# A change to a kernel

A Trainium2 kernel in raw Bass. Each change is traced through the code before it is run; then its result is given, and at the end why.

## The inputs

From the reference program:

~~~python
kernel_name = 'mk_prb_d1_jaxref_r4_65530d'
_drawn_inputs = setup_inputs
def setup_inputs(seed: int=0):
    np.random.seed(seed)
    _w = jnp.asarray
    def _L0_attn_setup():
        import jax, jax.numpy as jnp
        import numpy as np
        B, S, D_MODEL, N_HEADS = (2, 512, 512, 16)
        HEAD_DIM = D_MODEL // N_HEADS
        ROPE_BASE = 10000.0
        def _rope_cos_sin(seq_len, head_dim, dtype):
            inv_freq = 1.0 / ROPE_BASE ** (jnp.arange(0, head_dim, 2, dtype=jnp.float32) / head_dim)
            t = jnp.arange(seq_len, dtype=jnp.float32)
            freqs = jnp.outer(t, inv_freq)
            emb = jnp.concatenate([freqs, freqs], axis=-1)
            return (jnp.cos(emb).astype(dtype), jnp.sin(emb).astype(dtype))
        def _rotate_half(x):
            half = x.shape[-1] // 2
            return jnp.concatenate([-x[..., half:], x[..., :half]], axis=-1)
        def _apply_rope(q, k):
            cos, sin = _rope_cos_sin(q.shape[2], q.shape[3], q.dtype)
            cos = cos[None, None]
            sin = sin[None, None]
            q = q * cos + _rotate_half(q) * sin
            k = k * cos + _rotate_half(k) * sin
            return (q, k)
        key = jax.random.key(seed)
        kx, kq, kk, kv, ko = jax.random.split(key, 5)
        s = 1.0 / np.sqrt(D_MODEL)
        return {'x': jax.random.normal(kx, (B, S, D_MODEL), dtype=jnp.float32), 'Wq': jax.random.normal(kq, (D_MODEL, D_MODEL), dtype=jnp.float32) * s, 'Wk': jax.random.normal(kk, (D_MODEL, D_MODEL), dtype=jnp.float32) * s, 'Wv': jax.random.normal(kv, (D_MODEL, D_MODEL), dtype=jnp.float32) * s, 'Wo': jax.random.normal(ko, (D_MODEL, D_MODEL), dtype=jnp.float32) * s}
    _L0_attn_in = _L0_attn_setup()
    def _L0_ffn_setup():
        import jax, jax.numpy as jnp
        import numpy as np
        NUM_EXPERTS_PER_TOK = 2
        key = jax.random.key(seed)
        k1, k2, k3, k4 = jax.random.split(key, 4)
        B, S, D, O, E = (4, 512, 512, 512, 8)
        x = jax.random.normal(k1, (B, S, D), dtype=jnp.float32)
        gate_w = jax.random.normal(k2, (E, D), dtype=jnp.float32) * (1.0 / np.sqrt(D))
        expert_w = jax.random.normal(k3, (E, O, D), dtype=jnp.float32) * (1.0 / np.sqrt(D))
        expert_b = jax.random.normal(k4, (E, O), dtype=jnp.float32) * 0.01
        return {'x': x, 'gate_w': gate_w, 'expert_w': expert_w, 'expert_b': expert_b}
    _L0_ffn_in = _L0_ffn_setup()
    _d = {'L0_attn_x': _L0_attn_in['x'], 'L0_attn_Wq': _L0_attn_in['Wq'], 'L0_attn_Wk': _L0_attn_in['Wk'], 'L0_attn_Wv': _L0_attn_in['Wv'], 'L0_attn_Wo': _L0_attn_in['Wo'], 'L0_ffn_gate_w': _L0_ffn_in['gate_w'], 'L0_ffn_expert_w': _L0_ffn_in['expert_w'], 'L0_ffn_expert_b': _L0_ffn_in['expert_b']}
    _x0 = _d['L0_attn_x']
    _d['L0_attn_x'] = jax.random.normal(jax.random.fold_in(jax.random.key(seed), 1), (8, 512, 512), dtype=_x0.dtype)
    del _x0
    return _d
def setup_inputs(seed=0):
    import zlib
    import numpy as np
    out = dict(_drawn_inputs(seed))
    spreads = {}
    factors = {'L0_ffn_expert_b': 8.0}
    for name, (base, spread) in spreads.items():
        noise = np.random.default_rng([zlib.crc32(name.encode()), seed]).standard_normal(out[name].shape)
        drawn = base * np.exp(spread * noise) if base else spread * noise
        out[name] = jnp.asarray(drawn.astype(out[name].dtype))
    for name, factor in factors.items():
        out[name] = (out[name] * factor).astype(out[name].dtype)
    return out
~~~

## The kernel

This version passes the check below. Parts that the changes do not touch are left out, as marked.

~~~python
import numpy as np
import concourse.bass as bass
from concourse import mybir
F32 = mybir.dt.float32
F16 = mybir.dt.float16
BF16 = mybir.dt.bfloat16
I32 = mybir.dt.int32
ALU = mybir.AluOpType
ACT = mybir.ActivationFunctionType
AX = mybir.AxisListType
P = 128
EXP_ONE = 1 << 23
EPS = 1e-5
LOG_X = 11
LOG_W = 14
LOG_V = 20
MASKED = -3.0e38
class Steps:
    def __init__(self, engine, sem):
        self.engine, self.sem, self.n, self.before = engine, sem, 0, 0
    def link(self, ins, wait=None):
        self.n += 1
        ins.then_inc(self.sem, 1)
        (wait or type(self.engine).wait_ge)(self.engine, self.sem, self.before + self.n)
    def enter(self, per_turn):
        self.outside, self.per_turn = self.n, per_turn
    def turn(self, i):
        self.n, self.before = 0, self.outside + i * self.per_turn
    def leave(self, turns):
        assert self.n == self.per_turn, (self.n, self.per_turn)
        self.n, self.before = self.outside + turns * self.per_turn, 0
def moe_attention_layer(nc, x, w_all, gate, bias, trig, small, out):
    B, S, D = x.shape
    NM = w_all.shape[0]
    E = gate.shape[2]
    NQ = NM - E
    C = D // P
    J = S // P
    T = B * S
    NT = T // P
    NTILE = -(-(2 * NT + E - 1) // 4) * 4
    NCOL = E * NT + 8
    HG = 4
    G = D // P
    HD = P // HG
    N = B * G
# ... lines 47 to 49 left out
    xn_rows = nc.dram_tensor("xn_rows", (T, 2 * D), F16, kind="Internal").ap()
    slot_table = nc.dram_tensor("slot_table", (P * NCOL, 1), I32, kind="Internal").ap()
    qk_rows = nc.dram_tensor("qk_rows", (2, 2, P, 2, S), F16, kind="Internal").ap()
    y_rows = nc.dram_tensor("y_rows", (NTILE * P, D), F32, kind="Internal").ap()
    place = [nc.sbuf_base + 127 & ~127]
    def at(name, shape, dtype, offset=None):
        size = int(np.prod(shape[1:])) * (2 if dtype in (F16, BF16) else 4)
        o = place[0] if offset is None else offset
        t = nc.alloc_sbuf_tensor_at(name, shape, dtype, offset=o)
        place[0] = o + (size + 31 & ~31)
        return t
# ... lines 61 to 142 left out
    trig_sb = at("trig_sb", [P, 2, S], F32)
    plain = [at(f"plain_{n}", [P, S], F32) for n in "qk"]
    turned = [at(f"turned_{n}", [P, S], F32) for n in "qk"]
    qk_hl = [at(f"{n}_hl", [P, 2, S], F16) for n in "qk"]
    v_sb = [at(f"v_sb{u}", [P, J, P], F32) for u in range(2)]
    p_sb = [at(f"p_sb{u}", [P, 2, S], F32) for u in range(2)]
# ... lines 149 to 157 left out
    psum = nc.alloc_psum_tensor("psum", [P, 8, 512], F32)
    banks = [psum[:, i, :] for i in range(8)]
    def s_banks(u):
        return psum[:, BANK_S + 2 * u:BANK_S + 2 * u + 2, :]
    def half(bank):
        return banks[bank].bitcast(F16)
    def sem(name):
        return nc.alloc_semaphore(name)
# ... lines 166 to 186 left out
    v_summed, v_read, factors_done = sem("v_summed"), sem("v_read"), sem("factors_done")
    scores_done, shift_done, exp_done, pt_turned = (sem(n) for n in ("scores_done", "shift_done", "exp_done", "pt_turned"))
    pt_copied = [sem(f"pt_copied{u}") for u in range(2)]
    rden_done, pv_done, o_read, o_hi, o_lo = (sem(n) for n in ("rden_done", "pv_done", "o_read", "o_hi", "o_lo"))
    wo_done, wo_read, sum_done = (sem(n) for n in ("wo_done", "wo_read", "sum_done"))
# ... lines 192 to 195 left out
    BANK_XT, BANK_GATE, BANK_RANK = 0, 4, 6
    def scale_ops(dve, own, m, at=None):
        own.link(dve.tensor_scalar(expo[:, m].bitcast(F32), amax_all[:, m if at is None else at], 2.0 ** -60, None, ALU.max))
        own.link(dve.tensor_scalar(expo[:, m], expo[:, m], 0x7F800000, None, ALU.bitwise_and))
        own.link(dve.tensor_scalar(up[:, m], expo[:, m], -1.0, float((254 + LOG_W) * EXP_ONE), ALU.mult, ALU.add))
        return dve.tensor_scalar(down[:, m], expo[:, m], float(-(LOG_W + LOG_X) * EXP_ONE), None, ALU.add)
    def wait_apart(engine, on, value):
        engine.wait_ge(on, value)
        engine.sem_inc(waited_apart, 1)
    def fresh(engine, value):
        r = engine.alloc_register()
        engine.reg_mov(r, value)
        return engine.snap(r, min_val=1, max_val=B - 2)
    GM = NM
    BANK_S, BANK_PT, BANK_MISC = 0, 4, 6
    BANK_Q, BANK_O = BANK_MISC, BANK_MISC + 1
    UNITS = 2 * J
    PT_FILLS = 13
    FILL_R = 2
    def fill(n, a):
        return PT_FILLS * n + a - 3
    def fills(k):
        return {7: (0, 1), 0: (3,), 1: (4,), 2: (5,), 3: (6,), 4: (7, 8), 5: (9, 10), 6: (11, 12)}[k]
    BY_ACT = (1, FILL_R, 6, 8, 10, 12)
    def pt_bank(g, a):
        return (PT_FILLS * g + a - 3) % 2
    def fills_up_to(bank, b, g, a):
        return b * (G * PT_FILLS // 2) + (PT_FILLS * g + a - 3 - bank) // 2 + 1
    def two_on(b, g):
        if g + 2 < G:
            return b, g + 2
        return None if isinstance(b, int) and b == B - 1 else (b + 1, g + 2 - G)
    def part(k, a):
        i, pair = k // 2, k % 2
        n = i + 1
        if len(fills(k)) == 1:
            return ([(2 * pair + h, j, (h * n + j) * P) for h in range(2) for j in range(n)],
                    lambda bank: bank[:, 0:2 * n * P].rearrange("p (h j t) -> p h j t", h=2, j=n),
                    pT[:, 2 * pair:2 * pair + 2, 0:n, i * P:(i + 1) * P])
        h = 2 * pair + fills(k).index(a)
        return ([(h, j, j * P) for j in range(n)],
                lambda bank: bank[:, 0:n * P].rearrange("p (j t) -> p j t", j=n),
                pT[:, h, 0:n, i * P:(i + 1) * P])
    block = nc.Block()
    with block:
        @block.sync
        def _(sp):
            sp.dma_start(small_sb[:], small).then_inc(const_in, 16)
            sp.dma_start(gate_f[:], gate).then_inc(gate_in, 16)
            def load(b, u, first=False):
                if not first:
                    sp.wait_ge(xn_done, b - 1)
                sp.dma_start(x_in[u][:], x_v[bass.ds(b, 1)].rearrange("b p j d -> p (b j) d")).then_inc(x_loaded[u], 16)
                if not first:
                    sp.wait_ge(w_lo_done, b)
                sp.dma_start(w_in[u][:], w_all[bass.ds(b, 1)].rearrange("b p c d -> p (b c) d")).then_inc(w_loaded[u], 16)
            def store(b, u):
                sp.wait_ge(x_hi_done, b + 1)
                sp.wait_ge(x_lo_done, b + 1)
                sp.dma_start(xn_rows[bass.ds(b * S, S), :].rearrange("(j p) c -> p j c", p=P),
                             x_hl[u][:].rearrange("p j h d -> p j (h d)")).then_inc(xn_stored[u], 16)
# ... lines 257 to 280 left out
            def store_y(s, u):
                sp.wait_ge(y_scaled, s + 1)
                sp.dma_start(y_rows[bass.ds(s * P, P), :], y_sb[u][:]).then_inc(y_stored[u], 16)
# ... lines 284 to 290 left out
            sp.wait_ge(y_done, NTILE)
            def store_qk(what, b, g, first=False):
                n, u = G * b + g, g % 2
                wait_apart(sp, qk_lo, 2 * n + what + 1)
                if not first:
                    wait_apart(sp, (q_stacked, k_stacked)[what][u], 16 * 4 * (b * (G // 2) + g // 2))
                sp.dma_start(qk_rows[u, what], qk_hl[what][:]).then_inc(qk_stored[what], 16)
            def stack(what, b, g, first=False):
                stacks, done, order = ((q_stack, q_stacked, (0, 1, 0, 1)), (k_stack, k_stacked, (0, 0, 1, 1)))[what]
                n, u = G * b + g, g % 2
                wait_apart(sp, qk_stored[what], 16 * (n + 1))
                if not first:
                    wait_apart(sp, scores_done, UNITS * (n - 1))
                for place_no, half_no in enumerate(order):
                    sp.dma_start(stacks[u][place_no * HD:(place_no + 1) * HD, :, :],
                                 qk_rows[u, what].rearrange("(h p) f s -> f p h s", p=HD)[half_no]).then_inc(done[u], 16)
            def load_x(w, u):
                sp.dma_start(sum_sb[u][:], x_t[bass.ds(w, 1)].rearrange("w p d -> p (w d)")).then_inc(x_again[u], 16)
            def store_out(w, u, stores=None):
                sp.wait_ge(sum_done, w + 1)
                sp.dma_start(out_t[bass.ds(w, 1)].rearrange("w p d -> p (w d)"), sum_sb[u][:]).then_inc(out_stored[u], 16)
                if stores is not None:
                    wait_apart(sp, out_stored[u], 16 * stores)
                    load_x(w + 2, u)
            def attention_step(b, g, sums=True):
                ahead = two_on(b, g)
                if ahead:
                    for what in range(2):
                        store_qk(what, *ahead)
                if sums:
                    store_out(J * (b - 1) + g, g % 2, J // 2 * (b - 1) + g // 2 + 1)
                if ahead:
                    for what in range(2):
                        stack(what, *ahead)
# ... lines 325 to 343 left out
        def _(pool):
# ... lines 345 to 358 left out
            for u in range(2):
                last = pool.iota(token_no[u][:], [[P, J]], base=u * S, channel_multiplier=1)
                own.link(last) if u == 0 else last.then_inc(consts_made, 1)
            pool.wait_ge(amax_done, 1)
            pool.partition_all_reduce(amax_all[:, GM:GM + 1], amax[:, GM:GM + 1], P, bass.bass_isa.ReduceOp.max)\
                .then_inc(amax_everywhere, 1)
            def split(b, u):
                wait_apart(pool, amax_done, b + 2)
                pool.partition_all_reduce(amax_all[:, u:u + 1], amax[:, u:u + 1], P, bass.bass_isa.ReduceOp.max)\
                    .then_inc(amax_everywhere, 1)
                pool.wait_ge(x_hi_done, b + 1)
                pool.tensor_tensor(x_hl[u][:, :, 1, :], x_n[:], x_hl[u][:, :, 0, :], ALU.subtract).then_inc(x_lo_done, 1)
            def scatter(b, u, half_b):
                wait_apart(pool, target_done, b + 1)
                for j in range(J):
                    for k in range(2):
                        pool.indirect_dma_start(slot_table, bass.IndirectOffsetOnAxis(ap=target[u][:, k, j:j + 1], axis=0),
                                                token_no[u][:, j:j + 1], None).then_inc(scattered[u], 16)
                wait_apart(pool, scattered[u], 16 * 2 * J * (half_b + 1))
                own.link(pool.tensor_scalar(token_no[u][:], token_no[u][:], float(2 * S), None, ALU.add))
# ... lines 379 to 397 left out
            pool.wait_ge(w_lo_done, NM + 1)
            def gather(s, u, turn, first=False):
                col = pool.value_load(exp_col[0:1, 1, bass.ds(s, 1)], min_val=0, max_val=NCOL - 1)
                if not first:
                    pool.wait_ge(gathered[u], 16 * turn)
                    pool.wait_ge(xg_turned, s - 3)
                own.link(pool.tensor_copy(idx[u][:], tok_of[:, bass.ds(col, 1)]), wait_apart)
                pool.indirect_dma_start(x_g[u][:], None, xn_rows, bass.IndirectOffsetOnAxis(ap=idx[u][:], axis=0))\
                    .then_inc(gathered[u], 16)
# ... lines 407 to 414 left out
            def rope(what, n):
                w = 2 * n + what
                pool.wait_ge(qk_rotated, w + 1)
                own.link(pool.tensor_tensor(turned[what][:], turned[what][:], trig_sb[:, 1, :], ALU.mult))
                pool.tensor_tensor(plain[what][:], plain[what][:], turned[what][:], ALU.add).then_inc(qk_roped, 1)
            def low_qk(what, n):
                pool.wait_ge(qk_hi, 2 * n + what + 1)
                pool.tensor_tensor(qk_hl[what][:, 1, :], plain[what][:], qk_hl[what][:, 0, :], ALU.subtract).then_inc(qk_lo, 1)
            def low_o(n, u, g):
                pool.wait_ge(o_hi, n + 1)
                pool.tensor_tensor(o_hl[u][:, g, 1, :], o_sb[:], o_hl[u][:, g, 0, :], ALU.subtract).then_inc(o_lo, 1)
            def gather_y(w, u, first=False):
                if not first:
                    pool.wait_ge(sum_done, w - 1)
                own.link(pool.tensor_copy(idx_y[u][:], slots[:, :, bass.ds(w, 1)].rearrange("p k w -> p (k w)")), wait_apart)
                for k in range(2):
                    pool.indirect_dma_start(y_in[u][:, k, :], None, y_rows, bass.IndirectOffsetOnAxis(ap=idx_y[u][:, k:k + 1], axis=0))\
                        .then_inc(y_back[u], 16)
            def attention_step(b, u, g, prev=True, sums=True):
                n, ahead = G * b + g, two_on(b, g)
                if ahead:
                    rope(0, n + 2)
                if prev:
                    low_o(n - 1, u if g else 1 - u, (g - 1) % G)
                if ahead:
                    low_qk(0, n + 2)
                    rope(1, n + 2)
                    low_qk(1, n + 2)
                if sums:
                    gather_y(J * (b - 1) + g + 2, g % 2)
# ... lines 445 to 452 left out
            for g in range(G):
                attention_step(0, 0, g, prev=g > 0, sums=False)
            for w in range(2):
                gather_y(w, w, True)
# ... lines 457 to 469 left out
        def _(act):
            act.wait_ge(scale_done, 1)
            act.activation(gate_hl[:, :, 0:E], gate_f[:], ACT.Identity, scale=up[:, GM:GM + 1].bitcast(F32)).then_inc(w_hi_done, 1)
            def batch(b, u, half_b, first=False):
                act.wait_ge(var_done, b + 1)
                act.activation(std[:], var_eps[:], ACT.Sqrt).then_inc(std_done, 1)
                act.wait_ge(xn_done, b + 1)
                if not first:
                    act.wait_ge(xn_stored[u], 16 * half_b)
                    act.wait_ge(xt_done, J * (b - 1))
# ... lines 480 to 495 left out
            for m in range(E, NM):
                act.wait_ge(scale_done, m + 2)
                act.activation(w_att[:, m - E, 0, :, :], wq_in[m % 2][:], ACT.Identity,
                               scale=up[:, m:m + 1].bitcast(F32)).then_inc(w_hi_done, 1)
            def copy_xgT(s, u, first=False):
                act.wait_ge(xg_turned, s + 1)
                if not first:
                    act.wait_ge(y_done, s - 1)
                act.activation(x_gT[u][:], half(u).rearrange("p (c t) -> p c t", t=P), ACT.Copy).then_inc(xgT_copied, 1)
# ... lines 505 to 507 left out
            with act.Fori(1, NTILE // 2) as i:
                for u in range(2):
                    copy_xgT(2 * i + u, u)
            def high_qk(what, n, first=False):
                act.wait_ge(qk_roped, 2 * n + what + 1)
                if not first:
                    act.wait_ge(qk_stored[what], 16 * n)
                act.activation(qk_hl[what][:, 0, :], plain[what][:], ACT.Copy).then_inc(qk_hi, 1)
            def take_v(n, g, prev):
                act.wait_ge(v_summed, n + 1)
                if prev:
                    act.wait_ge(pv_done, n - 1)
                act.activation(v_sb[g % 2][:], banks[BANK_O][:].rearrange("p (j d) -> p j d", j=J), ACT.Copy,
                               scale=2.0 ** -LOG_V).then_inc(v_read, 1)
            def exps(b, g, k, free=True):
                n, i, pair = G * b + g, k // 2, k % 2
                W = (i + 1) * P
                act.wait_ge(shift_done, UNITS * n + k + 1)
                if free:
                    act.wait_ge(pt_turned, (fill(n, fills(k - 2)[-1]) if k >= 2 else fill(n, fills(7)[-1]) if k == 1
                                            else fill(n - 1, fills(6)[-1])) + 1)
                for h in range(2):
                    last = act.activation(p_sb[k % 2][:, h, 0:W], banks[BANK_S + 2 * (k % 2) + h][:, 0:W], ACT.Exp,
                                          bias=shift[:, k % 2, h:h + 1], scale=factors[:, 0:1],
                                          accum_out=den[g % 2][:, i, 2 * pair + h:2 * pair + h + 1])
                last.then_inc(exp_done, 1)
            def copy_pt(b, g, k, a):
                n = G * b + g
                bank = pt_bank(g, a)
                act.wait_ge(pt_turned, fill(n, a) + 1)
                _, view, to = part(k, a)
                act.activation(to, view(banks[BANK_PT + bank]), ACT.Copy).then_inc(pt_copied[bank], 1)
            def high_o(n, u, g):
                act.activation(o_hl[u][:, g, 0, :], o_sb[:], ACT.Copy).then_inc(o_hi, 1)
            def attention_step(b, u, g, prev=True, nxt=True):
                n = G * b + g
                exps(b, g, 0, prev)
                if prev:
                    copy_pt(b, g, 7, 1)
                exps(b, g, 1, prev)
                if prev:
                    bank = pt_bank(g, FILL_R)
                    act.wait_ge(pt_turned, fill(n, FILL_R) + 1)
                    if not (isinstance(n, int) and n == 1):
                        act.wait_ge(o_lo, n - 1)
                    act.activation(o_sb[:], banks[BANK_PT + bank][:], ACT.Copy).then_inc(pt_copied[bank], 1)
                exps(b, g, 2)
                if prev:
                    act.wait_ge(o_read, n)
                    if g == 1 and not (isinstance(b, int) and b < 2):
                        act.wait_ge(wo_done, J * (b - 1))
                    high_o(n - 1, u if g else 1 - u, (g - 1) % G)
                exps(b, g, 3)
                if two_on(b, g):
                    high_qk(0, n + 2)
                exps(b, g, 4)
                if prev:
                    act.wait_ge(pv_done, n)
                copy_pt(b, g, 3, 6)
                exps(b, g, 5)
                if two_on(b, g):
                    high_qk(1, n + 2)
                copy_pt(b, g, 4, 8)
                exps(b, g, 6)
                copy_pt(b, g, 5, 10)
                exps(b, g, 7)
                copy_pt(b, g, 6, 12)
                if nxt:
                    take_v(n + 1, g + 1, prev)
            act.wait_ge(y_scaled, NTILE)
            for n in range(2):
                for what in range(2):
                    high_qk(what, n, n == 0)
            take_v(0, 0, False)
            act.wait_ge(factors_done, 1)
            for g in range(G):
                attention_step(0, 0, g, prev=g > 0)
            with act.Fori(0, B // 2 - 1) as i:
                for u in range(2):
                    for g in range(G):
                        attention_step(2 * i + 1 + u, 1 - u, g)
            for g in range(G):
                attention_step(B - 1, 1, g, nxt=g < G - 1)
            copy_pt(B, 0, 7, 1)
            bank = pt_bank(0, FILL_R)
            act.wait_ge(pt_turned, fill(N, FILL_R) + 1)
            act.wait_ge(o_lo, N - 1)
            act.activation(o_sb[:], banks[BANK_PT + bank][:], ACT.Copy).then_inc(pt_copied[bank], 1)
            act.wait_ge(o_read, N)
            high_o(N - 1, 1, G - 1)
        @block.tensor
        def _(pe):
            pe.wait_ge(consts_made, 1)
            def ranks(b, v, first=False):
                bank = banks[BANK_RANK + v]
                pe.wait_ge(chosen_done, b + 1)
                if not first:
                    pe.wait_ge(rank_read, b - 1)
                for j in range(J + 1):
                    o = bank[:, j * E:(j + 1) * E]
                    for k in range(j + (j < J)):
                        now = pe.matmul(o, before16[:] if k == j else ones16[:], chosen[:, k * E:(k + 1) * E],
                                        start=k == 0, stop=k == min(j, J - 1))
                now.then_inc(rank_done, 1)
            def turn_x(b, u, first=False):
                pe.wait_ge(x_lo_done, b + 1)
                for j in range(J):
                    if not first:
                        pe.wait_ge(xT_copied, J * (b - 1) + j + 1)
                    for c in range(2 * C):
                        now = pe.transpose(half(BANK_XT + j)[:, c * P:(c + 1) * P],
                                           x_hl[u][:, j, c // C, c % C * P:(c % C + 1) * P], ident16[:])
                    now.then_inc(xt_done, 1)
            def gate_logits(b, v, first=False):
                bank = banks[BANK_GATE + v]
                pe.wait_ge(xT_copied, J * (b + 1))
                if not first:
                    pe.wait_ge(logit_read, b - 1)
                for j in range(J):
                    toks = bass.ds(b * S + j * P, P)
                    o = bank[:, j * 2 * E:(j + 1) * 2 * E]
                    pe.matmul(o, xT[:, 0, toks], gate_hl[:, 0, :], start=True, stop=False)
                    for c in range(C):
                        pe.matmul(o[:, 0:E], xT[:, C + c, toks], gate_hl[:, c, 0:E], start=False, stop=False)
                    for c in range(1, C):
                        now = pe.matmul(o, xT[:, c, toks], gate_hl[:, c, :], start=False, stop=c == C - 1)
                now.then_inc(gate_done, 1)
            turn_x(0, 0, True)
# ... lines 636 to 651 left out
            ranks(B - 1, 1)
            def turn_xg(s, u4, u2, turn, first=False):
                pe.wait_ge(gathered[u4], 16 * (turn + 1))
                if not first:
                    pe.wait_ge(xgT_copied, s - 1)
                for c in range(2 * C):
                    now = pe.transpose(half(u2)[:, c * P:(c + 1) * P], x_g[u4][:, c * P:(c + 1) * P], ident16[:])
                now.then_inc(xg_turned, 1)
            def expert(s, u, first=False):
                e = pe.value_load(exp_col[0:1, 0, bass.ds(s, 1)], min_val=0, max_val=E - 1)
                pe.wait_ge(xgT_copied, s + 1)
                if not first:
                    pe.wait_ge(y_scaled, s - 1)
                n = 0
# ... lines 666 to 685 left out
                expert(s, s % 2)
            def scores(b, g, k, free=True):
                n, i, pair = G * b + g, k // 2, k % 2
                W = (i + 1) * P
                if free:
                    pe.wait_ge(exp_done, UNITS * n + k - 1)
                for h in range(2):
                    o, head = banks[BANK_S + 2 * (k % 2) + h], 2 * pair + h
                    pe.matmul(o[:, 0:W], q_stack[g % 2][:, head, i * P:(i + 1) * P], k_stack[g % 2][:, head, 0:W],
                              start=True, stop=False)
                    last = pe.matmul(o[:, W - P:W], ident16[:], causal[:], start=False, stop=True)
                last.then_inc(scores_done, 1)
            def turn_p(b, g, k):
                n = G * b + g
                pe.wait_ge(exp_done, UNITS * (n - 1 if k == 7 else n) + k + 1)
                for a in fills(k):
                    bank = pt_bank(g, a)
                    wait = fills_up_to(bank, b, g, a) - 1
                    if not isinstance(wait, int) or wait > 0:
                        pe.wait_ge(pt_copied[bank], wait)
                    blocks, _, _ = part(k, a)
                    for head, j, col in blocks:
                        last = pe.transpose(banks[BANK_PT + bank][:, col:col + P], p_sb[k % 2][:, head % 2, j * P:(j + 1) * P], ident32[:])
                    last.then_inc(pt_turned, 1)
            def times_v(b, g, nxt=True):
                n = G * b + g
                for bank in range(2):
                    pe.wait_ge(pt_copied[bank], fills_up_to(bank, b, g, 1))
                pe.wait_ge(v_read, n + 1 if nxt else n)
                for j in range(J):
                    for h in range(HG):
                        last = pe.matmul(banks[BANK_O][h * HD:(h + 1) * HD, j * P:S], v_sb[(g - 1) % 2][:, j, h * HD:(h + 1) * HD],
                                         pT[:, h, j, j * P:S], start=j == 0, stop=j == J - 1)
                last.then_inc(pv_done, 1)
                bank = pt_bank(g, FILL_R)
                pe.wait_ge(rden_done, n)
                pe.wait_ge(pt_copied[bank], fills_up_to(bank, b, g, FILL_R) - 1)
                for i in range(J):
                    last = pe.transpose(banks[BANK_PT + bank][:, i * P:(i + 1) * P],
                                        rden_wide[:, i].rearrange("p h d -> p (h d)"), ident32[:])
                last.then_inc(pt_turned, 1)
            PASSES = ((0, 0), (0, 1), (1, 0))
            def project_qk(what, b, g, free):
                pieces = []
                for c in range(C):
                    for m, (xp, wp) in enumerate(PASSES):
                        def piece(c=c, m=m, xp=xp, wp=wp):
                            if c == 0 and m == 0 and free:
                                for s_, v_ in free:
                                    pe.wait_ge(s_, v_)
                            now = pe.matmul(banks[BANK_Q][:], w_att[:, what, wp, c, g * P:(g + 1) * P],
                                            xT[:, xp * C + c, bass.ds(b * S, S)],
                                            start=c == 0 and m == 0, stop=c == C - 1 and m == 2)
                            if c == C - 1 and m == 2:
                                now.then_inc(qk_summed, 1)
                        pieces.append(piece)
                return pieces
            def project_v(b, g, free):
                pieces = []
                for j in range(J):
                    for m, (xp, wp) in enumerate(PASSES):
                        def piece(j=j, m=m, xp=xp, wp=wp):
                            if j == 0 and m == 0 and free:
                                for s_, v_ in free:
                                    pe.wait_ge(s_, v_)
                            for c in range(C):
                                now = pe.matmul(banks[BANK_O][:, j * P:(j + 1) * P], xT[:, xp * C + c, bass.ds(b * S + j * P, P)],
                                                w_att[:, 2, wp, c, g * P:(g + 1) * P],
                                                start=m == 0 and c == 0, stop=m == 2 and c == C - 1)
                            if j == J - 1 and m == 2:
                                now.then_inc(v_summed, 1)
                        pieces.append(piece)
                return pieces
            def project_out(b, u, j, bank, free):
                pieces = []
                for c in range(C):
                    for m, (xp, wp) in enumerate(PASSES):
                        def piece(c=c, m=m, xp=xp, wp=wp):
                            if c == 0 and m == 0:
                                pe.wait_ge(o_lo, G * (b + 1))
                                for s_, v_ in free:
                                    pe.wait_ge(s_, v_)
                            now = pe.matmul(banks[bank][:], o_hl[u][:, c, xp, j * P:(j + 1) * P], w_att[:, 3, wp, c, :],
                                            start=c == 0 and m == 0, stop=c == C - 1 and m == 2)
                            if c == C - 1 and m == 2:
                                now.then_inc(wo_done, 1)
                        pieces.append(piece)
                return pieces
            def attention_step(b, u, g, prev=True, nxt=True, sums=True):
                n = G * b + g
                ahead, qk, wo, vs = two_on(b, g), [], [], []
                if ahead:
                    qk = project_qk(0, *ahead, [(qk_rotated, 2 * n + 4)]) + project_qk(1, *ahead, [(qk_rotated, 2 * n + 5)])
                if nxt:
                    vs = project_v(*((b, g + 1) if g + 1 < G else (b + 1, 0)), [(wo_read, J * (b - 1) + g + 1)] if sums else [(o_read, n)] if prev else [(v_read, 1)])
                if sums:
                    wo = project_out(b - 1, 1 - u, g, BANK_O, [(o_read, n)])
                fillers = [qk[:8], [], qk[8:16], qk[16:], wo[:7], wo[7:], vs[:6], vs[6:]]
                for done in (q_stacked, k_stacked):
                    pe.wait_ge(done[g % 2], 16 * 4 * (b * (G // 2) + g // 2 + 1))
                for k in range(UNITS):
                    scores(b, g, k, not (isinstance(n, int) and n == 0 and k < 2))
                    if k == 1 and prev:
                        times_v(b, g)
                    for piece in fillers[k]:
                        piece()
                    if k > 0:
                        turn_p(b, g, k - 1)
                    elif prev:
                        turn_p(b, g, 7)
            pe.wait_ge(xgT_copied, NTILE)
            pe.wait_ge(w_lo_done, NM + 1)
            for g in range(2):
                for what in range(2):
                    for piece in project_qk(what, 0, g, [(qk_rotated, 2 * g + what)] if g + what else []):
                        piece()
            for piece in project_v(0, 0, []):
                piece()
            pe.wait_ge(y_scaled, NTILE)
            for g in range(G):
                attention_step(0, 0, g, prev=g > 0, sums=False)
            with pe.Fori(0, B // 2 - 1) as i:
                for u in range(2):
                    for g in range(G):
                        attention_step(fresh(pe, 2 * i + 1 + u), 1 - u, g)
            for g in range(G):
                attention_step(B - 1, 1, g, nxt=g < G - 1)
            turn_p(B, 0, 7)
            times_v(B, 0, nxt=False)
            for j in range(J):
                for piece in project_out(B - 1, 1, j, BANK_O if j % 2 == 0 else BANK_Q,
                                         [(o_read, N), (qk_rotated, 2 * N)] if j < 2 else [(wo_read, J * (B - 1) + j - 1)]):
                    piece()
        @block.vector
        def _(dve):
# ... lines 821 to 829 left out
            dve.scalar_tensor_tensor(gate_hl[:, :, E:2 * E], gate_f[:], up[:, GM:GM + 1].bitcast(F32), gate_hl[:, :, 0:E],
                                     ALU.mult, ALU.subtract).then_inc(w_lo_done, 1)
            def normalise(b, u, half_b, first=False):
                dve.wait_ge(x_loaded[u], 16 * (half_b + 1))
                for j in range(J):
# ... lines 835 to 847 left out
                own.link(dve.scalar_tensor_tensor(rstd[:], r0[:], float(2 ** LOG_X), r1[:], ALU.mult, ALU.mult))
                if not first:
                    dve.wait_ge(x_hi_done, b)
                    dve.wait_ge(x_lo_done, b)
# ... lines 852 to 857 left out
            def low_part(b, u):
                dve.wait_ge(w_hi_done, b + 2)
                dve.scalar_tensor_tensor(w_exp[:, bass.ds(b, 1), 1, :, :].rearrange("p m c d -> p (m c d)"),
                                         w_in[u][:].rearrange("p c d -> p (c d)"), up[:, bass.ds(b, 1)].bitcast(F32),
                                         w_exp[:, bass.ds(b, 1), 0, :, :].rearrange("p m c d -> p (m c d)"),
                                         ALU.mult, ALU.subtract).then_inc(w_lo_done, 1)
            def over_e(ap):
                return ap.unsqueeze(2).broadcast_to([P, J, E])
            def route(b, u, half_b, first=False):
                dve.wait_ge(gate_done, b + 1)
                dve.tensor_reduce(out=logit[:], in_=banks[BANK_GATE + u][:, 0:2 * E * J].rearrange("p (j h e) -> p j e h", h=2, e=E),
                                  axis=AX.X, op=ALU.add).then_inc(logit_read, 1)
                dve.wait_ge(logit_read, b + 1)
                for k, of in enumerate((logit, rest)):
# ... lines 872 to 876 left out
                    if k == 0:
                        own.link(dve.scalar_tensor_tensor(rest[:], one_hot[0][:], MASKED, logit[:], ALU.mult, ALU.add))
                if not first:
                    dve.wait_ge(rank_done, b)
                dve.tensor_tensor(chosen[:].rearrange("p (j e) -> p j e", j=J), one_hot[0][:], one_hot[1][:], ALU.add)\
# ... lines 882 to 898 left out
            LINKS = 2 + 5 + 3 + 11 + 1 + 2 + 1 + 3
# ... lines 900 to 930 left out
            for n in (1, 2, 4):
                a, z = (0, 1) if n != 2 else (1, 0)
                own.link(dve.tensor_copy(ends[:, z, 0:n], ends[:, a, 0:n]))
                own.link(dve.tensor_tensor(ends[:, z, n:E], ends[:, a, n:E], ends[:, a, 0:E - n], ALU.add))
# ... lines 935 to 956 left out
            def largest(m):
                dve.wait_ge(w_loaded[m % 2], 16 * (m // 2 + 1))
                dve.tensor_reduce(out=amax[:, m:m + 1], in_=wq_in[m % 2][:], axis=AX.XY, op=ALU.max, apply_absolute_value=True).then_inc(amax_done, 1)
            largest(E)
            for m in range(E, NM):
                dve.wait_ge(amax_everywhere, m + 2)
                scale_ops(dve, own, bass.ds(m, 1)).then_inc(scale_done, 1)
                if m + 1 < NM and m == E:
                    largest(m + 1)
                dve.wait_ge(w_hi_done, m + 2)
                dve.scalar_tensor_tensor(w_att[:, m - E, 1, :, :], wq_in[m % 2][:], up[:, m:m + 1].bitcast(F32),
                                         w_att[:, m - E, 0, :, :], ALU.mult, ALU.subtract).then_inc(w_lo_done, 1)
                if m + 2 < NM and m >= E:
                    largest(m + 2)
            dve.wait_ge(bias_loaded, 16)
            dve.wait_ge(w_lo_done, NM + 1)
            def scale_y(s, u, turn, first=False):
                e = dve.value_load(exp_col[0:1, 0, bass.ds(s, 1)], min_val=0, max_val=E - 1)
                dve.wait_ge(y_done, s + 1)
                if not first:
                    dve.wait_ge(y_stored[u], 16 * turn)
                dve.scalar_tensor_tensor(y_sb[u][:], banks[4 + u % 2][:], down[:, bass.ds(e, 1)].bitcast(F32),
                                         bias_all[:, bass.ds(e, 1), :].rearrange("p e d -> p (e d)"), ALU.mult, ALU.add)\
                    .then_inc(y_scaled, 1)
# ... lines 981 to 995 left out
            swap = [(i + HD // 2) % HD for i in range(HD)]
            def rotate(what, n, first=False):
                w = 2 * n + what
                wait_apart(dve, qk_summed, w + 1)
                if not first:
                    wait_apart(dve, qk_lo, w - 1)
                dve.stream_shuffle(turned[what][:], banks[BANK_Q][:], swap)
                dve.tensor_tensor(plain[what][:], banks[BANK_Q][:], trig_sb[:, 0, :], ALU.mult).then_inc(qk_rotated, 1)
            def shifts(b, g, k):
                n, i = G * b + g, k // 2
                W = (i + 1) * P
                dve.wait_ge(scores_done, UNITS * n + k + 1)
                own.link(dve.tensor_reduce(out=top[:, k % 2, :], in_=s_banks(k % 2)[:, :, 0:W], axis=AX.X, op=ALU.max))
                dve.tensor_scalar(shift[:, k % 2, :], top[:, k % 2, :], factors[:, 1:2], None, ALU.mult).then_inc(shift_done, 1)
            def copy_pt(b, g, k, a):
                bank = pt_bank(g, a)
                dve.wait_ge(pt_turned, fill(G * b + g, a) + 1)
                _, view, to = part(k, a)
                dve.tensor_copy(to, view(banks[BANK_PT + bank])).then_inc(pt_copied[bank], 1)
            def reciprocals(n, g):
                dve.wait_ge(exp_done, UNITS * n)
                own.link(dve.reciprocal(rden[:, :, :, 0], den[(g - 1) % 2][:]))
                dve.tensor_copy(rden_wide[:], rden[:].broadcast_to([P, J, HG, HD])).then_inc(rden_done, 1)
            def normalise_o(b, g):
                n, bank = G * b + g, pt_bank(g, FILL_R)
                dve.wait_ge(pv_done, n)
                dve.wait_ge(pt_copied[bank], fills_up_to(bank, b, g, FILL_R))
                dve.tensor_tensor(o_sb[:], banks[BANK_O][:], o_sb[:], ALU.mult).then_inc(o_read, 1)
            def add_up(b, j, bank):
                u, w = j % 2, J * b + j
                dve.wait_ge(wo_done, w + 1)
                dve.wait_ge(x_again[u], 16 * (b * (J // 2) + j // 2 + 1))
                dve.scalar_tensor_tensor(sum_sb[u][:], banks[bank], factors[:, 2:3], sum_sb[u][:], ALU.mult, ALU.add)\
                    .then_inc(wo_read, 1)
                dve.wait_ge(wo_read, w + 1)
                dve.wait_ge(y_back[u], 32 * (b * (J // 2) + j // 2 + 1))
                own.link(dve.scalar_tensor_tensor(sum_sb[u][:], y_in[u][:, 0, :], w12[:, 0, bass.ds(w, 1)], sum_sb[u][:], ALU.mult, ALU.add))
                dve.scalar_tensor_tensor(sum_sb[u][:], y_in[u][:, 1, :], w12[:, 1, bass.ds(w, 1)], sum_sb[u][:], ALU.mult, ALU.add)\
                    .then_inc(sum_done, 1)
            def attention_step(b, g, prev=True, sums=True):
                n = G * b + g
                if prev:
                    reciprocals(n, g)
                shifts(b, g, 0)
                if prev:
                    copy_pt(b, g, 7, 0)
                shifts(b, g, 1)
                if prev:
                    dve.wait_ge(pv_done, n)
                copy_pt(b, g, 0, 3)
                shifts(b, g, 2)
                if prev:
                    normalise_o(b, g)
                if two_on(b, g):
                    rotate(0, n + 2)
                copy_pt(b, g, 1, 4)
                shifts(b, g, 3)
                copy_pt(b, g, 2, 5)
                for k, a in ((4, None), (5, 7), (6, 9), (7, 11)):
                    shifts(b, g, k)
                    if k == 4 and two_on(b, g):
                        rotate(1, n + 2)
                    if a:
                        copy_pt(b, g, k - 1, a)
                    if k == 5 and sums:
                        add_up(b - 1, g, BANK_O)
            for n in range(2):
                for what in range(2):
                    rotate(what, n, n == 0)
            for g in range(G):
                attention_step(0, g, prev=g > 0, sums=False)
            own.enter(2 * (G * (UNITS + 1) + J))
            with dve.Fori(0, B // 2 - 1) as i:
# ... lines 1069 to 1075 left out
            reciprocals(N, 0)
            copy_pt(B, 0, 7, 0)
            normalise_o(B, 0)
            for j in range(J):
                add_up(B - 1, j, BANK_O if j % 2 == 0 else BANK_Q)
def kernel(**inputs):
    from concourse import bacc
# ... lines 1083 to 1085 left out
    B, S, D = x.shape
    E = a["L0_ffn_gate_w"].shape[0]
    J, C, T = S // P, D // P, B * S
    NTILE = -(-(2 * (T // P) + E - 1) // 4) * 4
    def chunks(w):
        return w.T.reshape(C, P, w.shape[0]).transpose(1, 0, 2)
    mats = [a["L0_ffn_expert_w"][e] for e in range(E)] + [a["L0_attn_" + n] for n in ("Wq", "Wk", "Wv", "Wo")]
    HEAD = D // 16
# ... lines 1094 to 1098 left out
    trig = np.stack([np.tile(np.cos(emb) * down, (4, 1)), np.tile(np.sin(emb) * sign * down, (4, 1))], axis=1).astype(np.float32)
    small = np.concatenate([np.tile(E - np.arange(E), J), np.arange(E) * T, np.arange(NTILE)]).astype(np.float32)
    arrays = {
# ... lines 1102 to 1106 left out
        "small": np.tile(small, (P, 1)),
    }
    nc = bacc.Bacc("TRN2", target_bir_lowering=False, num_devices=1)
    args = [nc.dram_tensor(n, v.shape, mybir.dt.from_np(v.dtype), kind="ExternalInput").ap() for n, v in arrays.items()]
    out = nc.dram_tensor("out", x.shape, F32, kind="ExternalOutput").ap()
    moe_attention_layer(nc, *args, out)
    r = run_bass_kernel_spmd(nc, [arrays], core_ids=[0])
    return r.results[0]["out"]
~~~

## The check

Each version is built for the chip and then run in the instruction-level simulator with its race detector on. The run must end, and the outputs must be finite and agree with the reference within bounds. A version can fail by a data race, a semaphore race, a deadlock, NaN or inf, wrong values, a read of memory that it has not written, or a refusal by the build. The simulator fills memory that was never written with NaN and refuses most reads of bytes that still belong to an earlier tile.

## Change 1, to the kernel above

~~~diff
--- before.py
+++ after.py
@@ -211,12 +211,17 @@
     BANK_Q, BANK_O = BANK_MISC, BANK_MISC + 1
     UNITS = 2 * J
     PT_FILLS = 13
-    FILL_R = 2
+    FILL_R = 3
     def fill(n, a):
         return PT_FILLS * n + a - 3
-    def fills(k):
-        return {7: (0, 1), 0: (3,), 1: (4,), 2: (5,), 3: (6,), 4: (7, 8), 5: (9, 10), 6: (11, 12)}[k]
-    BY_ACT = (1, FILL_R, 6, 8, 10, 12)
+    def fills(k, first=False):
+        if first and k == 0:
+            return (FILL_R,)
+        return {7: (0, 1), 0: (2,), 1: (4,), 2: (5,), 3: (6,), 4: (7, 8), 5: (9, 10), 6: (11, 12)}[k]
+    def fill_r(b):
+        return 2 if isinstance(b, int) and b == B else FILL_R
+    def is_first(b, g):
+        return g == 0 and isinstance(b, int) and b == 0
     def pt_bank(g, a):
         return (PT_FILLS * g + a - 3) % 2
     def fills_up_to(bank, b, g, a):
@@ -524,7 +529,7 @@
                 W = (i + 1) * P
                 act.wait_ge(shift_done, UNITS * n + k + 1)
                 if free:
-                    act.wait_ge(pt_turned, (fill(n, fills(k - 2)[-1]) if k >= 2 else fill(n, fills(7)[-1]) if k == 1
+                    act.wait_ge(pt_turned, (fill(n, fills(k - 2, is_first(b, g))[-1]) if k >= 2 else fill(n, fills(7)[-1]) if k == 1
                                             else fill(n - 1, fills(6)[-1])) + 1)
                 for h in range(2):
                     last = act.activation(p_sb[k % 2][:, h, 0:W], banks[BANK_S + 2 * (k % 2) + h][:, 0:W], ACT.Exp,
@@ -545,14 +550,13 @@
                 if prev:
                     copy_pt(b, g, 7, 1)
                 exps(b, g, 1, prev)
+                exps(b, g, 2)
                 if prev:
-                    bank = pt_bank(g, FILL_R)
-                    act.wait_ge(pt_turned, fill(n, FILL_R) + 1)
+                    bank = pt_bank(g, fill_r(b))
+                    act.wait_ge(pt_turned, fill(n, fill_r(b)) + 1)
                     if not (isinstance(n, int) and n == 1):
                         act.wait_ge(o_lo, n - 1)
                     act.activation(o_sb[:], banks[BANK_PT + bank][:], ACT.Copy).then_inc(pt_copied[bank], 1)
-                exps(b, g, 2)
-                if prev:
                     act.wait_ge(o_read, n)
                     if g == 1 and not (isinstance(b, int) and b < 2):
                         act.wait_ge(wo_done, J * (b - 1))
@@ -589,8 +593,8 @@
             for g in range(G):
                 attention_step(B - 1, 1, g, nxt=g < G - 1)
             copy_pt(B, 0, 7, 1)
-            bank = pt_bank(0, FILL_R)
-            act.wait_ge(pt_turned, fill(N, FILL_R) + 1)
+            bank = pt_bank(0, fill_r(B))
+            act.wait_ge(pt_turned, fill(N, fill_r(B)) + 1)
             act.wait_ge(o_lo, N - 1)
             act.activation(o_sb[:], banks[BANK_PT + bank][:], ACT.Copy).then_inc(pt_copied[bank], 1)
             act.wait_ge(o_read, N)
@@ -698,7 +702,7 @@
             def turn_p(b, g, k):
                 n = G * b + g
                 pe.wait_ge(exp_done, UNITS * (n - 1 if k == 7 else n) + k + 1)
-                for a in fills(k):
+                for a in fills(k, is_first(b, g)):
                     bank = pt_bank(g, a)
                     wait = fills_up_to(bank, b, g, a) - 1
                     if not isinstance(wait, int) or wait > 0:
@@ -717,9 +721,9 @@
                         last = pe.matmul(banks[BANK_O][h * HD:(h + 1) * HD, j * P:S], v_sb[(g - 1) % 2][:, j, h * HD:(h + 1) * HD],
                                          pT[:, h, j, j * P:S], start=j == 0, stop=j == J - 1)
                 last.then_inc(pv_done, 1)
-                bank = pt_bank(g, FILL_R)
+                bank = pt_bank(g, fill_r(b))
                 pe.wait_ge(rden_done, n)
-                pe.wait_ge(pt_copied[bank], fills_up_to(bank, b, g, FILL_R) - 1)
+                pe.wait_ge(pt_copied[bank], fills_up_to(bank, b, g, fill_r(b)) - 1)
                 for i in range(J):
                     last = pe.transpose(banks[BANK_PT + bank][:, i * P:(i + 1) * P],
                                         rden_wide[:, i].rearrange("p h d -> p (h d)"), ident32[:])
@@ -780,19 +784,22 @@
                     vs = project_v(*((b, g + 1) if g + 1 < G else (b + 1, 0)), [(wo_read, J * (b - 1) + g + 1)] if sums else [(o_read, n)] if prev else [(v_read, 1)])
                 if sums:
                     wo = project_out(b - 1, 1 - u, g, BANK_O, [(o_read, n)])
-                fillers = [qk[:8], [], qk[8:16], qk[16:], wo[:7], wo[7:], vs[:6], vs[6:]]
+                fillers = [qk[:4], [], qk[4:12], qk[12:18], qk[18:24], wo, vs[:4], vs[4:]]
                 for done in (q_stacked, k_stacked):
                     pe.wait_ge(done[g % 2], 16 * 4 * (b * (G // 2) + g // 2 + 1))
                 for k in range(UNITS):
-                    scores(b, g, k, not (isinstance(n, int) and n == 0 and k < 2))
-                    if k == 1 and prev:
-                        times_v(b, g)
+                    if k != 2:
+                        scores(b, g, k, not (isinstance(n, int) and n == 0 and k < 2))
                     for piece in fillers[k]:
                         piece()
                     if k > 0:
                         turn_p(b, g, k - 1)
                     elif prev:
                         turn_p(b, g, 7)
+                    if k == 1:
+                        scores(b, g, 2)
+                        if prev:
+                            times_v(b, g)
             pe.wait_ge(xgT_copied, NTILE)
             pe.wait_ge(w_lo_done, NM + 1)
             for g in range(2):
@@ -1017,9 +1024,9 @@
                 own.link(dve.reciprocal(rden[:, :, :, 0], den[(g - 1) % 2][:]))
                 dve.tensor_copy(rden_wide[:], rden[:].broadcast_to([P, J, HG, HD])).then_inc(rden_done, 1)
             def normalise_o(b, g):
-                n, bank = G * b + g, pt_bank(g, FILL_R)
+                n, bank = G * b + g, pt_bank(g, fill_r(b))
                 dve.wait_ge(pv_done, n)
-                dve.wait_ge(pt_copied[bank], fills_up_to(bank, b, g, FILL_R))
+                dve.wait_ge(pt_copied[bank], fills_up_to(bank, b, g, fill_r(b)))
                 dve.tensor_tensor(o_sb[:], banks[BANK_O][:], o_sb[:], ALU.mult).then_inc(o_read, 1)
             def add_up(b, j, bank):
                 u, w = j % 2, J * b + j
@@ -1040,10 +1047,10 @@
                 if prev:
                     copy_pt(b, g, 7, 0)
                 shifts(b, g, 1)
+                shifts(b, g, 2)
                 if prev:
                     dve.wait_ge(pv_done, n)
-                copy_pt(b, g, 0, 3)
-                shifts(b, g, 2)
+                copy_pt(b, g, 0, fills(0, is_first(b, g))[0])
                 if prev:
                     normalise_o(b, g)
                 if two_on(b, g):
~~~

### Trace

1. Hunks, in order.
 - Constants: `FILL_R` goes 2 → 3, `fills(0)` becomes `(2,)`, or `(FILL_R,)` on the first step. `fill_r(b)` gives 2 at b == B. `is_first` is new and `BY_ACT` goes.
 - `exps`: the `pt_turned` target for k >= 2 uses `is_first`.
 - ACT step: `exps(b, g, 2)` moves before the `o_sb` copy. ACT tail uses `fill_r(B)`.
 - `turn_p`: loops over `fills(k, is_first(b, g))`.
 - `times_v`: its second half uses `fill_r(b)`.
 - PE step: fillers are resliced; `scores(b,g,2)` and `times_v` move after `turn_p(0)`.
 - `normalise_o`: uses `fill_r(b)`.
 - DVE step: `shifts(2)` moves ahead of the `pv_done` wait, and `copy_pt(0, ...)` takes the new number.

2. Do fill numbers match PE order? `fill(n,a)` = 13n + a - 3. Step 0 on PE: turn_p(0) with a=3 is fill 0, turn_p(1) is 1, and a=5..12 are 2..9. Step 1: turn_p(7) a=0,1 are 10, 11; turn_p(0) a=2 is 12; the rden transposes a=3 are 13; turn_p(1) a=4 is 14. A middle step is the same with 13n added. The end: turn_p(B,0,7) gives 13N-3 and 13N-2. `times_v(B,0)` with `fill_r` = 2 gives 13N-1, with no turn_p(0) between. ACT's `fill(N, fill_r(B)) + 1` is 13N, the count after that increment. Numbers are gapless.

3. Does any engine choose differently from PE? `is_first` needs an int 0 and g == 0. Inside `Fori`, b is an expression or a snapped register of at least 1, so it is False. ACT, PE and DVE all pass int 0 on the first step. `fill_r` gives 2 only for int B, passed by `times_v(B, 0, nxt=False)`, `normalise_o(B, 0)` and the ACT tail. `part` calls `fills(0)` without the flag, but the length is 1 either way and its one-fill branch ignores a. All sides agree.

4. PT banks. Parity of a: for step 1, a=0 (fill 10) and a=2 (12) share bank 0; a=1 (11) and a=3 (13) share bank 1. turn_p(0) waits `fills_up_to(0,0,1,2) - 1` = (12//2+1) - 1 = 6: fills 0,2,4,6,8,10 copied. `times_v` waits on bank 1 for (12//2+1) - 1 = 6: fills 1,3,...,11. turn_p(1), a=4, fill 14, waits for 7, so for DVE's copy of fill 12. turn_p(2), a=5, waits for ACT's R copy. On step 0, fills 0 and 1 compute waits of 0 and skip. At B, fill 13N-1 is odd (N even), so bank 1; its predecessor there is 13N-3, a=0, which the -1 wait covers.

5. `pt_copied[bank]` is raised by two engines. Can a wait be met by the wrong increment? The copy of each fill needs its `pt_turned`, and that turn waits for the prior copy on the bank, so increments to one bank are chained. Who copies: DVE takes 0,2,4,5,7,9,11 and ACT takes 1,3,6,8,10,12 in a general step. Every fill has exactly one copier. On step 0 DVE takes fill 0 through `fills(0, is_first(b, g))[0]` = 3, and R does not exist there.

6. `p_sb[0]`: may exps(2) overwrite it before turn_p(0) has read it? Its wait is `fill(n,2)+1`, which is 13 in step 1, exactly after turn_p(0). Step 0: `fill(0,3)+1` = 1, right. exps(3) waits for a=4 (turn_p(1)), exps(1) for a=1, both right.

7. S banks and `shift`: scores(2) now precedes `times_v` and waits `exp_done` >= 8n+1, so exps(0), and before it shifts(0), have finished with banks 0 and 1. shifts(2) overwrites `shift[:,0,:]` only after `scores_done` 8n+3, which follows exp 0. The `scores_done` order 0,1,2,3 is kept because the loop skips k == 2 and the call sits at the end of k == 1. `den` for exps(2) is `den[g % 2]`, while `reciprocals` reads the other.

8. `pT`: the next step's blocks must not land while PV reads. DVE still has `dve.wait_ge(pv_done, n)` ahead of `copy_pt(0, 2)`. ACT's first new-step copy, a=6, keeps its `pv_done` wait. PV itself waits on both banks up to a=1. For step 1: bank 0 (11//2+1) = 6, bank 1 (10//2+1) = 6, meaning fills through 11. The a=2 copy is not required there, so no cycle with DVE's `pv_done` wait.

9. `o_sb`: ACT copies R after `o_lo` n-1, so Pool has read the old contents; at int n == 1 there are none. `normalise_o` waits for bank(3)'s full count, then raises `o_read`; ACT waits for it before `high_o`. In `times_v`, `rden_wide` is covered by `rden_done`; its next overwrite follows `normalise_o`, which waited for R's copy and hence the transposes.

10. Deadlock at the front of a middle step? PE: scores 0, qk[:4], turn 7, scores 1, turn 0, scores 2, PV, R. DVE reaches shifts(2) after `copy_pt(7,0)` and shifts(1), needing only items before PV. `rden_done` was raised at DVE's start. ACT exps(2) needs shifts(2) and turn_p(0), both before PV. Then R copy, `normalise_o`, `high_o`. `v_read` n+1 comes from the end of ACT's step n-1. No circle.

11. Resliced qk fillers. There are 24 pieces, 12 per matrix; 4+8+6+6 = 24. The Q sum ends in k=2, before turn_p(1); DVE's `rotate(0, n+2)` precedes `copy_pt(1,4)`, so its `qk_summed` arrives. K's first piece in k=3 waits `qk_rotated` 2n+5, raised by `rotate(0)`, whose needs (R copied, PV, `qk_lo` 2n+3 from the prior step) are all earlier. K ends in k=4. DVE's `rotate(1)` follows shifts(4), which needs scores(4), issued before those pieces. DVE's `copy_pt(2,5)` before it needs turn_p(2) of k=3. ACT's `high_qk(1)` follows exps(5), and PE holds nothing back for it.

12. wo and vs. wo is 12 pieces, all in k=5, waiting `o_lo` G*b and `o_read` n. Pool's low_o needs rope(0), hence `rotate(0)`, and `o_hi`; done without k=5. DVE `add_up` at k=5 waits `copy_pt(4,7)` (turn_p(4), after wo) and `wo_done`. vs[:4] in k=6 waits `wo_read`, raised there. turn_p(4)'s a=8 needs ACT's a=6 copy, reached before high_qk(1). BANK_O thus stays in order PV, read, wo, read, V.

13. vs split at 4 lies inside column group j=1. Clearing `has_written` spans the whole 2 KiB bank per the Trainium skill's PSUM page, so an intruding start in BANK_O would spoil it. Between the halves PE writes only S and PT banks, and group 0 is complete. Values hold. The qk splits likewise touch only BANK_Q.

14. `BY_ACT` has no printed reader; some lines are left out, so nothing further can be said. DVE links per step are unchanged, so `own.leave` should still agree. DVE's Fori body is left out.

15. Nothing found fails. The riskiest new access is exps(2) writing `p_sb[0]` ahead of the R copy; `fill(n, fills(k - 2, is_first(b, g))[-1])` closes it, and `fill_r` closes the tail. The forecast is a pass.

Verdict before the run: it passes the check (chance of passing: 90 in 100).

### Result

The version passed the check.

## Why change 1 passed

A near version deadlocked:

~~~text
DeadlockException: Deadlock detected!
simulate(): machine quiescent with 8 timeline(s) still parked — deadlock:
  The program has branches, so an instruction said to be still to come may never run.
  Core 0: ACT is stuck at I-3503 (EventSemaphore, just before kernel.py:597): pt_turned (Sem168) is 416 and must be >= 417. Everything found on this core that adds to it has run; PE I-11140 (Matmult, kernel.py:726) is the last in program order.
  Core 0: PL is stuck at I-1968 (TensorTensor, kernel.py:428): o_hi (Sem174) is 31 and must be >= 32. ACT I-3506 (Activation, kernel.py:544) would add 1, but comes 2 instructions after I-3503, where ACT is stuck.
[cut]
~~~

From that version to this one (the hunks that bear on the fault; one other is left out):

~~~diff
--- before.py
+++ after.py
@@ -219,4 +219,6 @@
             return (FILL_R,)
         return {7: (0, 1), 0: (2,), 1: (4,), 2: (5,), 3: (6,), 4: (7, 8), 5: (9, 10), 6: (11, 12)}[k]
+    def fill_r(b):
+        return 2 if isinstance(b, int) and b == B else FILL_R
     def is_first(b, g):
         return g == 0 and isinstance(b, int) and b == 0
@@ -592,6 +594,6 @@
                 attention_step(B - 1, 1, g, nxt=g < G - 1)
             copy_pt(B, 0, 7, 1)
-            bank = pt_bank(0, FILL_R)
-            act.wait_ge(pt_turned, fill(N, FILL_R) + 1)
+            bank = pt_bank(0, fill_r(B))
+            act.wait_ge(pt_turned, fill(N, fill_r(B)) + 1)
             act.wait_ge(o_lo, N - 1)
             act.activation(o_sb[:], banks[BANK_PT + bank][:], ACT.Copy).then_inc(pt_copied[bank], 1)
@@ -720,7 +722,7 @@
                                          pT[:, h, j, j * P:S], start=j == 0, stop=j == J - 1)
                 last.then_inc(pv_done, 1)
-                bank = pt_bank(g, FILL_R)
+                bank = pt_bank(g, fill_r(b))
                 pe.wait_ge(rden_done, n)
-                pe.wait_ge(pt_copied[bank], fills_up_to(bank, b, g, FILL_R) - 1)
+                pe.wait_ge(pt_copied[bank], fills_up_to(bank, b, g, fill_r(b)) - 1)
                 for i in range(J):
                     last = pe.transpose(banks[BANK_PT + bank][:, i * P:(i + 1) * P],
@@ -1023,7 +1025,7 @@
                 dve.tensor_copy(rden_wide[:], rden[:].broadcast_to([P, J, HG, HD])).then_inc(rden_done, 1)
             def normalise_o(b, g):
-                n, bank = G * b + g, pt_bank(g, FILL_R)
+                n, bank = G * b + g, pt_bank(g, fill_r(b))
                 dve.wait_ge(pv_done, n)
-                dve.wait_ge(pt_copied[bank], fills_up_to(bank, b, g, FILL_R))
+                dve.wait_ge(pt_copied[bank], fills_up_to(bank, b, g, fill_r(b)))
                 dve.tensor_tensor(o_sb[:], banks[BANK_O][:], o_sb[:], ALU.mult).then_inc(o_read, 1)
             def add_up(b, j, bank):
~~~

The weakest place is the tail. There PE runs `turn_p(B, 0, 7)` and then `times_v(B, 0, nxt=False)`, with no `turn_p(B, 0, 0)` between them. With N = 8 × 4 = 32, the two transposed parts are fills 413 and 414 and the reciprocal transposes are fill 415, so `pt_turned` ends at 416. Moving the reciprocals to a=3 elsewhere leaves a=2 unused at B. `return 2 if isinstance(b, int) and b == B else FILL_R` takes that number: `fill(N, 2) + 1` is 416, the bank is 1, and PE's wait is 207, met by the odd fills 1 to 413.

The near version kept `FILL_R` = 3. ACT's tail waits for `fill(N, FILL_R) + 1` = 417, which matches "pt_turned (Sem168) is 416 and must be >= 417", with every increment already run. `high_o(N - 1, 1, G - 1)` follows on ACT, so `o_hi` stays at 31 and Pool parks at 32.

By the code, its `normalise_o` also needed `pt_copied[0]` at 209, one more than the 208 even fills up to 414; ACT's copy behind the parked wait would have raised it, so this wait only follows from the first. The printed part of the message does not show that wait. The deciding rule comes from the code: a wait's target must not exceed the increments issued.

The trace in hindsight. The forecast was right. Step 2 decided it: it numbered the tail 13N-3, 13N-2, 13N-1 and set ACT's target at 13N = 416, exactly the count in the near version's message. Step 4 put fill 415 on bank 1 behind fill 413, and step 3 showed that all engines choose alike. Steps 10 to 12, on the new PE order and filler slices, are borne out by the pass for the simulator; nothing here was run on a chip. Step 14 left `BY_ACT` and the DVE `Fori` body open as left-out lines; the pass settles both for the check.

To carry over. When a numbered fill is moved past another in a pipelined loop, number the peeled tail by hand too: if it skips the fill now numbered lower, its waits and bank parity may need their own value, and the last target must not exceed the total increments.
